# A change to a kernel

A Trainium2 kernel in Tile. Each change is traced through the code before it is run; then its result is given, and at the end why.

## The inputs

The reference program's inputs, by name, type and shape:

~~~text
x: float32 [32, 128, 128]
ctx_1024: float32 [32, 77, 128]
mask_1x1xSxS2_ik0: int32 [1, 1, 128, 77]
L0_xattn_W_q: float32 [128, 128]
L0_xattn_b_q: float32 [128]
L0_xattn_W_k: float32 [128, 128]
L0_xattn_b_k: float32 [128]
L0_xattn_W_v: float32 [128, 128]
L0_xattn_b_v: float32 [128]
L0_xattn_W_o: float32 [128, 128]
L0_xattn_b_o: float32 [128]
L0_ffn_Wp: float32 [128, 128]
L0_ffn_sim_matrix: float32 [8, 128]
L0_ffn_temperature: float32 []
L0_ffn_W1: float32 [8, 128, 512]
L0_ffn_b1: float32 [8, 512]
L0_ffn_W2: float32 [8, 512, 128]
L0_ffn_b2: float32 [8, 128]
~~~

## The kernel

This version passes the check below.

~~~python
import math
from contextlib import ExitStack
import concourse.bass as bass
import concourse.tile as tile
from concourse import mybir
from concourse.masks import make_identity
from concourse._compat import with_exitstack
F32 = mybir.dt.float32
I32 = mybir.dt.int32
U32 = mybir.dt.uint32
BF16 = mybir.dt.bfloat16
AF = mybir.ActivationFunctionType
ALU = mybir.AluOpType
AX = mybir.AxisListType
PSUM = bass.MemoryType.PSUM
P = 128
NB = 32
S = 128
SK = 77
D = 128
H = 16
DK = D // H
G = 4
J = H // G
E = 8
F = 512
FC = F // P
BB = 4
NBLK = NB // BB
TB = BB * S
W = 256
WH = W // P
LIST = NB * S
NT = (2 * NB * S + E * (W - 1)) // W
EARLY = 5
NT1 = -(-(2 * EARLY * TB - E * (W - 1)) // W)
NT2 = NT - NT1
ROW = D + 1
NPART = 3 * H
SCALE = 1.0 / math.sqrt(DK)
WCOLS = F + FC * D + FC + D
AHEAD = 3
ZR = 8
FAR = 1 << 20
EPS_LN = 1e-5
EPS_L2SQ = 1e-24
NEG = -3e38
@with_exitstack
def kernel_body(
    ctx: ExitStack,
    tc: tile.TileContext,
    x: bass.AP,
    ctxT_d: bass.AP,
    mask: bass.AP,
    wqT_d: bass.AP,
    bq_d: bass.AP,
    wkT_d: bass.AP,
    bk_d: bass.AP,
    wvT_d: bass.AP,
    bv_d: bass.AP,
    woT_d: bass.AP,
    bo_d: bass.AP,
    wpT_d: bass.AP,
    sim_d: bass.AP,
    temp_d: bass.AP,
    w1_d: bass.AP,
    b1T_d: bass.AP,
    w2_d: bass.AP,
    b2T_d: bass.AP,
    out: bass.AP,
):
    nc = tc.nc
    cpool = ctx.enter_context(tc.tile_pool(name="const", bufs=1))
    keep = ctx.enter_context(tc.tile_pool(name="keep", bufs=1))
    ctx.enter_context(tc.manual_schedule())
    def const_load(shape, src, name, eng):
        t = cpool.tile(shape, F32, name=name)
        eng.dma_start(out=t, in_=src)
        return t
    wkT = const_load([D, D], wkT_d, "wkT", nc.scalar)
    wqT = const_load([D, D], wqT_d, "wqT", nc.scalar)
    bk = const_load([D, 1], bk_d, "bk", nc.scalar)
    mask_sb = cpool.tile([S, SK], I32, name="mask_sb")
    nc.scalar.dma_start(out=mask_sb, in_=mask)
    bq = const_load([D, 1], bq_d, "bq", nc.scalar)
    x2, ctxT = [], []
    def load_block():
        i = len(x2)
        x2.append(keep.tile([S, BB, D], F32, name=f"x2_{i}"))
        nc.sync.dma_start(
            out=x2[i], in_=x[i * BB : (i + 1) * BB].rearrange("b s d -> s b d")
        )
        ctxT.append(cpool.tile([D, BB * SK], F32, name=f"ctxT{i}"))
        nc.sync.dma_start(out=ctxT[i], in_=ctxT_d[:, i * BB * SK : (i + 1) * BB * SK])
    load_block()
    load_block()
    wvT = const_load([D, D], wvT_d, "wvT", nc.sync)
    ident = cpool.tile([P, P], F32, name="ident")
    make_identity(nc, ident)
    neghalf = cpool.tile([P, 2 * BB], F32, name="neghalf")
    nc.gpsimd.memset(neghalf, -0.5)
    wo = cpool.tile([P, 2, D], F32, name="wo")
    nc.gpsimd.memset(wo, 0.0)
    ones_bf = cpool.tile([P, P], BF16, name="ones_bf")
    nc.gpsimd.memset(ones_bf, 1.0)
    before = cpool.tile([P, P], BF16, name="before")
    nc.gpsimd.affine_select(
        before, ones_bf, pattern=[[1, P]], compare_op=ALU.is_gt, fill=0.0,
        base=0, channel_multiplier=-1,
    )
    sel = cpool.tile([P, H, SK], BF16, name="sel")
    nc.gpsimd.memset(sel, 0.0)
    nc.gpsimd.affine_select(
        sel, sel, pattern=[[0, H], [-1, SK]], compare_op=ALU.not_equal, fill=1.0,
        base=-NPART, channel_multiplier=1,
    )
    seen = cpool.tile([S, SK], F32, name="seen")
    nc.vector.memset(seen, NEG)
    zeros = cpool.tile([S, SK], F32, name="zeros")
    nc.vector.memset(zeros, 0.0)
    ones_k = cpool.tile([SK, SK], F32, name="ones_k")
    nc.vector.memset(ones_k, 1.0)
    warm = cpool.tile([P, 1], F32, name="warm")
    nc.scalar.activation(warm, neghalf[:, 0:1], AF.Exp)
    ident_bf = cpool.tile([P, P], BF16, name="ident_bf")
    nc.vector.tensor_copy(ident_bf, ident)
    headmask = cpool.tile([P, J], F32, name="headmask")
    nc.vector.tensor_reduce(
        headmask,
        ident.rearrange("p (g j d) -> p j g d", g=G, j=J),
        AX.XY,
        ALU.add,
    )
    lower = cpool.tile([P, 1], F32, name="lower")
    nc.vector.tensor_reduce(
        lower,
        ident.rearrange("p (m h d) -> p h m d", m=H // 2, h=2)[:, 0],
        AX.XY,
        ALU.add,
    )
    upper = cpool.tile([P, 1], F32, name="upper")
    nc.vector.tensor_scalar(upper, lower, -1.0, 1.0, op0=ALU.mult, op1=ALU.add)
    hsel = cpool.tile([NPART, H], F32, name="hsel")
    nc.vector.tensor_reduce(
        hsel, ident[:NPART, :NPART].rearrange("p (a h) -> p h a", h=H), AX.X, ALU.add
    )
    bqs = cpool.tile([D, 1], F32, name="bqs")
    def iota(shape, pattern, name, base=0, channel=0):
        t = cpool.tile(shape, F32, name=name)
        nc.gpsimd.iota(
            t, pattern=pattern, base=base, channel_multiplier=channel,
            allow_small_or_imprecise_dtypes=True,
        )
        return t
    vblks = []
    def clear_values():
        v = cpool.tile([SK, BB, H, 4 * DK], F32, name=f"vblk{len(vblks)}")
        nc.gpsimd.memset(v, 0.0)
        fields = v.rearrange("k b (a c h) e -> k b a c h e", a=2, h=2)
        for a in range(2):
            for h in range(2):
                at0 = 2 * DK * h + DK * (1 - a)
                nc.gpsimd.memset(fields[:, :, a, :, h, at0 : at0 + DK], 1.0)
        vblks.append(v)
    top = keep.tile([P, NB, 2], F32, name="top")
    run = keep.tile([P, E], F32, name="run")
    lists = nc.dram_tensor("lists", (E * LIST, ROW), F32, kind="Internal").ap()
    wall = nc.dram_tensor("wall", (E, P, WCOLS), F32, kind="Internal").ap()
    both = nc.dram_tensor("both", (2 * NB * S, D), F32, kind="Internal").ap()
    def unordered(ins, group):
        tc.declare_no_dep(ins.ins, group=group, reason="rows differ")
        tc.add_to_no_dep_group(group, ins.ins)
    def beyond(ins):
        tc.declare_no_dep(ins.ins, group="first tiles", reason="slots behind theirs")
        tc.add_to_no_dep_group("later slots", ins.ins)
    def inverse_root(pool, out, v, tag):
        n = v.shape[-1]
        nc.gpsimd.tensor_tensor(out, v, neghalf[:, :n], ALU.pow)
        t = pool.tile([P, n], F32, tag=tag, name=tag)
        nc.gpsimd.tensor_tensor(t, out, out, ALU.mult)
        nc.gpsimd.tensor_tensor(t, t, v, ALU.mult)
        nc.gpsimd.tensor_scalar(t, t, -0.5, 1.5, op0=ALU.mult, op1=ALU.add)
        nc.gpsimd.tensor_tensor(out, out, t, ALU.mult)
    att = ExitStack()
    a1 = ctx.enter_context(tc.tile_pool(name="att1", bufs=1))
    p2 = ctx.enter_context(tc.tile_pool(name="att2", bufs=2))
    p3 = ctx.enter_context(tc.tile_pool(name="att3", bufs=3))
    psum = att.enter_context(tc.tile_pool(name="psum", bufs=1, space=PSUM))
    psA01 = psum.tile([P, 2, 512], F32, name="psA01")
    psA2 = psum.tile([P, 512], F32, name="psA2")
    psA3 = psum.tile([P, 512], F32, name="psA3")
    psB01 = psum.tile([P, 2, 512], F32, name="psB01")
    psB2 = psum.tile([P, 512], F32, name="psB2")
    psB3 = psum.tile([P, 512], F32, name="psB3")
    psA = [psA01[:, 0, :], psA01[:, 1, :], psA2, psA3]
    psB = [psB01[:, 0, :], psB01[:, 1, :], psB2, psB3]
    zrow = cpool.tile([P, ZR * ROW], F32, name="zrow")
    def clear(n):
        nc.sync.dma_start(
            out=lists[n * P * ZR : (n + 1) * P * ZR, :].rearrange("(p n) c -> p (n c)", n=ZR),
            in_=zrow,
        )
    made = {}
    def load_output():
        made["woT"] = const_load([D, D], woT_d, "woT", nc.sync)
        with nc.allow_non_contiguous_dma(reason="one column"):
            made["bv"] = const_load([D, 1], bv_d.rearrange("a d -> d a"), "bv", nc.sync)
        made["bo"] = const_load([1, D], bo_d, "bo", nc.sync)
        for n in range(H):
            a, m = divmod(n, H // 2)
            nc.sync.dma_start(
                out=wo[2 * DK * m + DK * a : 2 * DK * m + DK * (a + 1), a, :],
                in_=woT_d[n * DK : (n + 1) * DK, :],
            )
    def load_gate():
        made["wpT"] = const_load([D, D], wpT_d, "wpT", nc.sync)
        made["sim"] = const_load([E, D], sim_d, "sim", nc.sync)
        made["temp"] = const_load([P, 1], temp_d.to_broadcast([P, 1]), "temp", nc.sync)
        made["b2T"] = const_load([D, E], b2T_d, "b2T", nc.sync)
    def output_bias(bank):
        nc.tensor.matmul(bank[0:1, :D], made["bv"], made["woT"], start=True, stop=True)
        bsum = a1.tile([1, D], F32, name="bsum")
        nc.vector.tensor_tensor(bsum, bank[0:1, :D], made["bo"], ALU.add)
        bparts = a1.tile([1, 3, D], BF16, name="bparts")
        rest = a1.tile([1, D], F32, name="rest")
        nc.vector.tensor_copy(bparts[:, 0, :], bsum)
        nc.vector.tensor_tensor(rest, bsum, bparts[:, 0, :], ALU.subtract)
        nc.vector.tensor_copy(bparts[:, 1, :], rest)
        nc.vector.tensor_tensor(bparts[:, 2, :], rest, bparts[:, 1, :], ALU.subtract)
        bo3 = made["bo3"] = a1.tile([3, D], BF16, name="bo3")
        nc.sync.dma_start(out=bo3, in_=bparts.rearrange("a n d -> a (n d)"))
    def expert_bias(bank):
        nc.tensor.transpose(bank[:E, :D], made["b2T"], ident)
        made["b2"] = a1.tile([E, D], F32, name="b2")
        nc.vector.tensor_copy(made["b2"], bank[:E, :D])
    def lay_out(e):
        if e < E:
            nc.sync.dma_start(out=wall[e, :, :F], in_=w1_d[e])
            nc.sync.dma_start(
                out=wall[e, :, F : F + FC * D].rearrange("p (c d) -> p c d", c=FC),
                in_=w2_d[e].rearrange("(c p) d -> p c d", p=P),
            )
            return
        with nc.allow_non_contiguous_dma(reason="a few bytes a partition, once"):
            nc.sync.dma_start(
                out=wall[:, :, F + FC * D : F + FC * D + FC].rearrange("e p c -> p e c"),
                in_=b1T_d.rearrange("p (e c) -> p e c", e=E),
            )
        nc.sync.dma_start(
            out=wall[:, :, F + FC * D + FC :],
            in_=made["b2"].unsqueeze(1).to_broadcast([E, P, D]),
        )
    def similarities():
        sq = a1.tile([E, D], F32, name="simsq")
        nc.vector.tensor_tensor(sq, made["sim"], made["sim"], ALU.mult)
        sn = a1.tile([P, 1], F32, name="simnorm")
        nc.gpsimd.memset(sn, 1.0)
        nc.vector.tensor_reduce(sn[:E], sq, AX.X, ALU.add)
        nc.vector.tensor_scalar(sn[:E], sn[:E], EPS_L2SQ, None, op0=ALU.max)
        rn = a1.tile([P, 1], F32, name="simroot")
        inverse_root(a1, rn, sn, "simroot_t")
        made["simn"] = a1.tile([E, D], F32, name="simn")
        nc.vector.tensor_scalar(made["simn"], made["sim"], rn[:E], None, op0=ALU.mult)
        rtemp = made["rtemp"] = a1.tile([P, 1], F32, name="rtemp")
        nc.vector.reciprocal(rtemp, made["temp"])
    def turn_gate(bank):
        nc.tensor.transpose(bank[:, :E], made["simn"], ident[:E, :E])
        nc.tensor.transpose(bank[:, E : E + D], made["wpT"], ident)
        made["simT"] = a1.tile([D, E], F32, name="simT")
        nc.vector.tensor_copy(made["simT"], bank[:, :E])
        made["wp"] = a1.tile([D, D], F32, name="wp")
        nc.vector.tensor_copy(made["wp"], bank[:, E : E + D])
    def join_gate(bank):
        wps = made["wps"] = a1.tile([D, D + E], F32, name="wps")
        nc.vector.tensor_copy(wps[:, :D], made["wpT"])
        nc.tensor.matmul(bank[:, :E], made["wp"], made["simT"], start=True, stop=True)
        nc.vector.tensor_copy(wps[:, D:], bank[:, :E])
    mvs, inv, shift = {}, {}, {}
    def mv_of(k):
        if k not in mvs:
            mvs[k] = p2.tile([S, 2, BB, 2], F32, tag="mv", name="mv")
        return mvs[k]
    def stats(mv, src):
        st = p3.tile([S, nc.vector.BN_STATS_DIM], F32, tag="st", name="st")
        nc.vector.bn_stats(st, src)
        nc.vector.bn_aggr(mv, st)
    def stats1(i, b):
        stats(mv_of(i - 3)[:, 1, b, :], x2[i][:, b, :])
    def roots(k):
        lo, hi = (0 if k >= 0 else BB), (2 * BB if k + 3 < NBLK else BB)
        mv = mvs[k].rearrange("s a b c -> s (a b) c")
        ve = p2.tile([P, 2 * BB], F32, tag="ve", name="ve")
        rs = p2.tile([P, 2 * BB], F32, tag="rs", name="rs")
        sh = p2.tile([P, 2 * BB], F32, tag="sh", name="sh")
        cols = slice(lo, hi)
        nc.gpsimd.tensor_scalar(ve[:, cols], mv[:, cols, 1], EPS_LN, None, op0=ALU.add)
        inverse_root(p2, rs[:, cols], ve[:, cols], "rs_t")
        nc.gpsimd.tensor_tensor(sh[:, cols], mv[:, cols, 0], rs[:, cols], ALU.mult)
        nc.gpsimd.tensor_scalar(sh[:, cols], sh[:, cols], -1.0, None, op0=ALU.mult)
        inv[k], shift[k] = rs, sh
    def normed(dst, i, b, k, second):
        c = b + (0 if second else BB)
        nc.scalar.activation(
            dst, x2[i][:, b, :], AF.Identity,
            bias=shift[k][:, c : c + 1], scale=inv[k][:, c : c + 1],
        )
    xns, xnTs, qs, ks, kblks = {}, {}, {}, {}, {}
    def norm1(i):
        xns[i] = p2.tile([S, BB, D], F32, tag="xn", name="xn")
        for b in range(BB):
            normed(xns[i][:, b, :], i, b, i - 3, False)
    def turn1(i, bank):
        for b in range(BB):
            nc.tensor.transpose(bank[:, b * S : (b + 1) * S], xns[i][:, b, :], ident)
        xnTs[i] = p2.tile([D, TB], F32, tag="xnT", name="xnT")
        nc.scalar.copy(xnTs[i], bank)
    def project_q(i, bank):
        nc.tensor.matmul(bank, wqT, xnTs[i], start=True, stop=True)
        qs[i] = p2.tile([D, TB], F32, tag="q", name="q")
        nc.scalar.activation(qs[i], bank, AF.Identity, bias=bqs, scale=SCALE)
    def project_k(i, bank):
        nc.tensor.matmul(bank[:, : BB * SK], wkT, ctxT[i], start=True, stop=True)
        ks[i] = p2.tile([D, BB, SK], F32, tag="k", name="k")
        nc.scalar.activation(
            ks[i].rearrange("d b k -> d (b k)"), bank[:, : BB * SK], AF.Identity, bias=bk
        )
    def spread_k(i):
        kblks[i] = p2.tile([D, BB, J, SK], F32, tag="kblk", name="kblk")
        for j in range(J):
            nc.scalar.activation(
                kblks[i][:, :, j, :], ks[i], AF.Copy, scale=headmask[:, j : j + 1]
            )
    def project_v(i, bank):
        for b in range(BB):
            nc.tensor.matmul(
                bank[:SK, b * D : (b + 1) * D], ctxT[i][:, b * SK : (b + 1) * SK], wvT,
                start=True, stop=True,
            )
        src = bank[:SK].rearrange("k (b a c h d) -> k b a c h d", b=BB, a=2, h=2, d=DK)
        dst = vblks[i % 2].rearrange("k b (a c h) e -> k b a c h e", a=2, h=2)
        for a in range(2):
            for h in range(2):
                at0 = 2 * DK * h + DK * a
                nc.scalar.copy(
                    dst[:, :, a, :, h, at0 : at0 + DK], src[:, :, a, :, h, :]
                )
    mxs, parts, pTs, cTs, sums = {}, {}, {}, {}, {}
    def maxima(t):
        i, b = divmod(t, BB)
        for g in range(G):
            nc.tensor.matmul(
                psA[g][:, : J * SK], ident_bf, maskq.rearrange("s j k -> s (j k)"),
                start=True, stop=False,
            )
        for g in range(G):
            rows = slice(32 * g, 32 * g + 32)
            nc.tensor.matmul(
                psA[g][:, : J * SK],
                qs[i][rows, b * S : (b + 1) * S],
                kblks[i][rows, b].rearrange("d j k -> d (j k)"),
                start=False, stop=True,
            )
        mxs[t] = p3.tile([S, H], F32, tag="mx", name="mx")
        nc.vector.tensor_reduce(
            mxs[t][:, : 2 * J].rearrange("s (g j) -> s g j", g=2),
            psA01[:, :, : J * SK].rearrange("s g (j k) -> s g j k", j=J),
            AX.X, ALU.max,
        )
        for g in (2, 3):
            nc.vector.tensor_reduce(
                mxs[t][:, g * J : (g + 1) * J],
                psA[g][:, : J * SK].rearrange("s (j k) -> s j k", j=J),
                AX.X, ALU.max,
            )
    def split(t):
        p = p3.tile([S, 3, H], BF16, tag="parts", name="parts")
        r = p3.tile([S, H], F32, tag="rest", name="rest_m")
        nc.gpsimd.tensor_copy(p[:, 0, :], mxs[t])
        nc.gpsimd.tensor_tensor(r, mxs[t], p[:, 0, :], ALU.subtract)
        nc.gpsimd.tensor_copy(p[:, 1, :], r)
        nc.gpsimd.tensor_tensor(p[:, 2, :], r, p[:, 1, :], ALU.subtract)
        parts[t] = p
    def turn_parts(t):
        nc.tensor.matmul(
            psA[3][:NPART, :S], parts[t].rearrange("s n h -> s (n h)"), ident_bf,
            start=True, stop=True,
        )
        nc.scalar.copy(adds[t % 3][:NPART], psA[3][:NPART, :S])
    def exponentials(t):
        i, b = divmod(t, BB)
        for j in range(J):
            for g in range(G):
                rows = slice(32 * g, 32 * g + 32)
                nc.tensor.matmul(
                    psB[g][:SK, j * S : (j + 1) * S],
                    kblks[i][rows, b, j, :],
                    qs[i][rows, b * S : (b + 1) * S],
                    start=(j == 0), stop=False,
                )
        for g in range(G):
            for j in range(J):
                nc.tensor.matmul(
                    psB[g][:SK, j * S : (j + 1) * S], sel[: NPART + SK, g * J + j, :],
                    adds[t % 3], start=False, stop=(j == J - 1),
                )
        pTs[t] = p2.tile([SK, H, S], F32, tag="pT", name="pT")
        nc.scalar.activation(
            pTs[t][:, : 2 * J, :].rearrange("k (g j) s -> k g (j s)", g=2),
            psB01[:SK], AF.Exp,
        )
        for g in (2, 3):
            nc.scalar.activation(
                pTs[t][:, g * J : (g + 1) * J, :].rearrange("k j s -> k (j s)"),
                psB[g][:SK], AF.Exp,
            )
    def context(t):
        i, b = divmod(t, BB)
        pc = psB[0][:, : 2 * S].rearrange("p (a s) -> p a s", a=2)
        for a in range(2):
            for h in range(2):
                for c in range(4):
                    n = a * (H // 2) + 2 * c + h
                    sums[t] = nc.tensor.matmul(
                        pc[32 * c : 32 * c + 32, a, :], vblks[i % 2][:, b, n, :],
                        pTs[t][:, n, :], start=(h == 0), stop=(h == 1),
                    )
        dn = p2.tile([P, S], F32, tag="dn", name="dn")
        nc.scalar.activation(dn, pc[:, 0, :], AF.Copy, scale=upper)
        nc.vector.scalar_tensor_tensor(
            dn, pc[:, 1, :], lower, dn, op0=ALU.mult, op1=ALU.add
        )
        nc.vector.reciprocal(dn, dn)
        rd = p2.tile([P, S], F32, tag="rd", name="rd")
        nc.vector.stream_shuffle(rd, dn, [p ^ DK for p in range(32)])
        cTs[t] = p2.tile([P, 2, S], F32, tag="cT", name="cT")
        nc.vector.tensor_tensor(
            cTs[t], pc, rd.unsqueeze(1).to_broadcast([P, 2, S]), ALU.mult
        )
    def output(t):
        i, b = divmod(t, BB)
        po = psA[1][:, :D]
        nc.tensor.matmul(po, ones_bf[:3, :], made["bo3"], start=True, stop=False)
        for a in range(2):
            nc.tensor.matmul(
                po, cTs[t][:, a, :], wo[:, a, :], start=False, stop=(a == 1)
            )
        nc.vector.tensor_tensor(x2[i][:, b, :], po, x2[i][:, b, :], ALU.add)
        stats(mv_of(i)[:, 0, b, :], x2[i][:, b, :])
    rows, xn2Ts, nsqs, gates, hots, picks, places, slots = ({} for _ in range(8))
    def norm2(k):
        rows[k] = p2.tile([P, 2, BB, ROW], F32, tag="rows", name="rows")
        nc.gpsimd.iota(
            rows[k][:, :, :, D : D + 1].bitcast(I32),
            pattern=[[1, 2], [2 * S, BB], [0, 1]],
            base=2 * S * BB * k, channel_multiplier=2,
        )
        for b in range(BB):
            normed(rows[k][:, 0, b, :D], k, b, k, True)
        nc.scalar.copy(rows[k][:, 1, :, :D], rows[k][:, 0, :, :D])
    def turn2(k, bank):
        for b in range(BB):
            nc.tensor.transpose(bank[:, b * S : (b + 1) * S], rows[k][:, 0, b, :D], ident)
        xn2Ts[k] = p2.tile([D, TB], F32, tag="xn2T", name="xn2T")
        nc.scalar.copy(xn2Ts[k], bank)
    def project_gate(k, h, bank):
        if h == 0:
            nsqs[k] = p2.tile([P, BB], F32, tag="nsq", name="nsq")
            gates[k] = p2.tile([P, BB, E], F32, tag="gate", name="gate")
        pp = bank[:, : 2 * (D + E)].rearrange("s (b e) -> s b e", b=2)
        for b in range(2):
            c = 2 * h + b
            nc.tensor.matmul(
                pp[:, b, :], xn2Ts[k][:, c * S : (c + 1) * S], made["wps"], start=True, stop=True
            )
        for b in range(2):
            junk = p2.tile([S, D], F32, tag="junk", name="junk")
            nc.scalar.activation(
                junk, pp[:, b, :D], AF.Square,
                accum_out=nsqs[k][:, 2 * h + b : 2 * h + b + 1],
            )
        nc.vector.tensor_copy(gates[k][:, 2 * h : 2 * h + 2, :], pp[:, :, D:])
    def gate_scale(k):
        nsq, gate = nsqs[k], gates[k]
        nc.gpsimd.tensor_scalar(nsq, nsq, EPS_L2SQ, None, op0=ALU.max)
        rn = p2.tile([P, BB], F32, tag="rn", name="rn")
        inverse_root(p2, rn, nsq, "rn_t")
        nc.gpsimd.tensor_scalar(rn, rn, made["rtemp"], None, op0=ALU.mult)
        nc.gpsimd.tensor_tensor(
            gate, gate, rn.unsqueeze(2).to_broadcast([P, BB, E]), ALU.mult
        )
    def choose(k):
        gate = gates[k]
        best = p2.tile([P, BB, E], F32, tag="best", name="best")
        at = p2.tile([P, BB, E], U32, tag="at", name="at")
        for b in range(BB):
            nc.vector.max(best[:, b, :], gate[:, b, :])
            nc.vector.max_index(at[:, b, :], best[:, b, :], gate[:, b, :])
        nc.vector.tensor_copy(top[:, k * BB : (k + 1) * BB, :], best[:, :, 0:2])
        atf = p2.tile([P, BB, 2], F32, tag="atf", name="atf")
        nc.vector.tensor_copy(atf, at[:, :, 0:2])
        hot = p2.tile([P, BB, 2, E], F32, tag="hot", name="hot")
        nc.vector.tensor_tensor(
            hot.rearrange("p b k e -> p (b k) e"),
            made["iota_e"].unsqueeze(1).to_broadcast([P, 2 * BB, E]),
            atf.rearrange("p b k -> p (b k)").unsqueeze(2).to_broadcast([P, 2 * BB, E]),
            ALU.is_equal,
        )
        pick = p2.tile([P, BB, E], BF16, tag="pick", name="pick")
        nc.vector.tensor_tensor(pick, hot[:, :, 0, :], hot[:, :, 1, :], ALU.max)
        hots[k], picks[k] = hot, pick
    def count(k, bank):
        pick = picks[k]
        before_ps, all_ps = bank[:, : BB * E], bank[:, 256 : 256 + E]
        nc.tensor.matmul(
            before_ps, before, pick.rearrange("p b e -> p (b e)"), start=True, stop=False
        )
        for b in range(BB - 1):
            nc.tensor.matmul(
                before_ps[:, (b + 1) * E :].rearrange("p (n e) -> p n e", e=E),
                ones_bf,
                pick[:, b : b + 1, :].to_broadcast([P, BB - 1 - b, E]),
                start=False, stop=(b == BB - 2),
            )
        for b in range(BB):
            nc.tensor.matmul(
                all_ps, ones_bf, pick[:, b, :], start=(b == 0), stop=(b == BB - 1)
            )
        places[k] = p2.tile([P, BB, E], F32, tag="place", name="place")
        nc.vector.tensor_tensor(
            places[k],
            before_ps.rearrange("p (b e) -> p b e", e=E),
            run.unsqueeze(1).to_broadcast([P, BB, E]),
            ALU.add,
        )
        nc.vector.tensor_tensor(run, all_ps, run, ALU.add)
    def slot_of(k):
        hot = hots[k]
        for n in range(2):
            nc.gpsimd.tensor_tensor(hot[:, :, n, :], hot[:, :, n, :], places[k], ALU.mult)
        slotf = p2.tile([P, BB, 2], F32, tag="slotf", name="slotf")
        nc.vector.tensor_reduce(
            slotf.rearrange("p b k -> p (b k)"),
            hot.rearrange("p b k e -> p (b k) e"), AX.X, ALU.add,
        )
        slots[k] = p2.tile([P, BB, 2], U32, tag="slot", name="slot")
        nc.vector.tensor_scalar(slots[k], slotf, float(FAR), None, op0=ALU.add)
    def send(k, lo, hi, after=None):
        for n in range(lo, hi):
            b, c = divmod(n, 2)
            ins = nc.gpsimd.indirect_dma_start(
                out=lists,
                out_offset=bass.IndirectOffsetOnAxis(ap=slots[k][:, b, c : c + 1], axis=0),
                in_=rows[k][:, c, b, :],
                in_offset=None,
                bounds_check=E * LIST - 1,
                oob_is_err=False,
            )
            unordered(ins, "lists")
            if k >= EARLY:
                beyond(ins)
            if after is not None and n == lo:
                tc.add_manual_dep(
                    ins.ins, after.ins.name,
                    mybir.DependencyInfo(
                        mybir.DependencyClass.Sync, mybir.DependencyReason.SCHED_ONLY
                    ),
                    reason="not beside the value product",
                )
    project_k(0, psB[2])
    nc.vector.tensor_scalar(bqs, bq, SCALE, None, op0=ALU.mult)
    for b in range(BB):
        stats1(0, b)
    roots(-3)
    spread_k(0)
    nc.vector.copy_predicated(seen, mask_sb, zeros)
    maskq = cpool.tile([S, J, SK], BF16, name="maskq")
    nc.vector.tensor_copy(maskq, seen.unsqueeze(1).to_broadcast([S, J, SK]))
    nc.tensor.transpose(psA[0][:SK, :S], seen, ident)
    seenT = a1.tile([SK, S], F32, name="seenT")
    nc.vector.tensor_copy(seenT, psA[0][:SK, :S])
    vis = a1.tile([SK, S], F32, name="vis")
    nc.vector.tensor_scalar(vis, seenT, -1.0, None, op0=ALU.is_ge)
    nc.tensor.matmul(psA[1][:SK, :S], ones_k, vis, start=True, stop=True)
    xns[0] = p2.tile([S, BB, D], F32, tag="xn", name="xn")
    for b in range(BB):
        nc.vector.tensor_scalar(
            xns[0][:, b, :], x2[0][:, b, :],
            inv[-3][:, BB + b : BB + b + 1], shift[-3][:, BB + b : BB + b + 1],
            op0=ALU.mult, op1=ALU.add,
        )
    turn1(0, psB[0])
    project_q(0, psB[1])
    nc.vector.tensor_scalar(
        sel[:NPART], hsel.unsqueeze(2).to_broadcast([NPART, H, SK]), -1.0, None,
        op0=ALU.mult,
    )
    nc.vector.reciprocal(vis, psA[1][:SK, :S])
    maskT = a1.tile([SK, S], BF16, name="maskT")
    nc.vector.scalar_tensor_tensor(
        maskT, vis, 0.0, seenT, op0=ALU.mult, op1=ALU.add
    )
    adds = []
    for n in range(3):
        m = a1.tile([NPART + SK, S], BF16, name=f"adds{n}")
        nc.sync.dma_start(out=m[NPART:], in_=maskT)
        adds.append(m)
    for b in range(BB):
        stats1(1, b)
    clear_values()
    project_v(0, psB[3])
    load_block()
    load_output()
    tb = ctx.enter_context(tc.tile_pool(name="tab", bufs=1))
    taken = tb.tile([P, E], F32, name="taken")
    upto = tb.tile([P, E, E], F32, name="upto")
    where, voids = [], []
    def set_up():
        made["iota_e"] = iota([P, E], [[1, E]], "iota_e")
        made["iota_t"] = iota([P, NT2], [[1, NT2]], "iota_t")
        made["iota_w"] = iota([P, WH], [[P, WH]], "iota_w", channel=1)
        made["begin"] = iota([P, E], [[LIST, E]], "begin", base=-FAR)
        nc.vector.tensor_copy(run, made["begin"])
        nc.vector.tensor_tensor(
            upto,
            made["iota_e"].unsqueeze(1).to_broadcast([P, E, E]),
            made["iota_e"].unsqueeze(2).to_broadcast([P, E, E]),
            ALU.is_le,
        )
    def table(name, nt, rest):
        def new(shape, what, dtype=F32):
            return tb.tile(shape, dtype, name=what + name)
        def by_tile(t):
            return t.unsqueeze(2).to_broadcast([P, nt, E])
        def by_expert(t):
            return t.unsqueeze(1).to_broadcast([P, nt, E])
        count = new([P, E], "count")
        nc.vector.tensor_tensor(count, run, made["begin"], ALU.subtract)
        yield
        whole_i = new([P, E], "whole_i", I32)
        nc.vector.tensor_scalar(
            whole_i, count, float(W - 1 if rest else 0), None, op0=ALU.add
        )
        yield
        nc.vector.tensor_scalar(
            whole_i, whole_i, int(math.log2(W)), None, op0=ALU.arith_shift_right
        )
        yield
        tiles = new([P, E], "tiles")
        nc.vector.tensor_copy(tiles, whole_i)
        yield
        if rest:
            nc.vector.tensor_tensor(tiles, tiles, taken, ALU.subtract)
            yield
        to = new([P, E, E], "to")
        nc.vector.tensor_tensor(
            to, upto, tiles.unsqueeze(1).to_broadcast([P, E, E]), ALU.mult
        )
        yield
        cum = new([P, E], "cum")
        nc.vector.tensor_reduce(cum, to, AX.X, ALU.add)
        yield
        past = new([P, nt, E], "past")
        nc.vector.tensor_tensor(
            past, by_expert(cum), by_tile(made["iota_t"][:, :nt]), ALU.is_le
        )
        yield
        of = new([P, nt], "of")
        nc.vector.tensor_reduce(of, past, AX.X, ALU.add)
        yield
        nc.vector.tensor_tensor(past, past, by_expert(tiles), ALU.mult)
        yield
        skip = new([P, nt], "skip")
        nc.vector.tensor_reduce(skip, past, AX.X, ALU.add)
        yield
        nc.vector.tensor_tensor(skip, made["iota_t"][:, :nt], skip, ALU.subtract)
        yield
        w = new([P, nt, 2], "where", I32)
        if rest:
            own = new([P, nt, E], "own")
            nc.vector.tensor_tensor(own, by_expert(made["iota_e"]), by_tile(of), ALU.is_equal)
            yield
            has = new([P, nt, E], "has")
            nc.vector.tensor_tensor(has, own, by_expert(count), ALU.mult)
            yield
            left = new([P, nt], "left")
            nc.vector.tensor_reduce(left, has, AX.X, ALU.add)
            yield
            nc.vector.tensor_tensor(own, own, by_expert(taken), ALU.mult)
            yield
            before_it = new([P, nt], "before_it")
            nc.vector.tensor_reduce(before_it, own, AX.X, ALU.add)
            yield
            nc.vector.tensor_tensor(skip, skip, before_it, ALU.add)
            yield
            nc.vector.scalar_tensor_tensor(
                skip, of, float(E), skip, op0=ALU.is_lt, op1=ALU.mult
            )
            yield
            nc.vector.tensor_scalar(of, of, float(E - 1), None, op0=ALU.min)
            yield
            nc.vector.scalar_tensor_tensor(
                left, skip, -float(W), left, op0=ALU.mult, op1=ALU.add
            )
            yield
        else:
            nc.vector.tensor_tensor(taken, cum, tiles, ALU.subtract)
            yield
            nc.vector.tensor_scalar(
                taken, taken, -1.0, float(nt), op0=ALU.mult, op1=ALU.add
            )
            yield
            nc.vector.tensor_scalar(taken, taken, 0.0, None, op0=ALU.max)
            yield
            nc.vector.tensor_tensor(taken, taken, tiles, ALU.min)
            yield
        nc.vector.tensor_copy(w[:, :, 0], of)
        yield
        nc.vector.tensor_scalar(skip, skip, float(W), None, op0=ALU.mult)
        yield
        nc.vector.scalar_tensor_tensor(
            w[:, :, 1], of, float(LIST), skip, op0=ALU.mult, op1=ALU.add
        )
        where.extend(w[:, t, :] for t in range(nt))
        yield
        if rest:
            void = new([P, nt, WH], "void")
            nc.vector.tensor_tensor(
                void,
                left.unsqueeze(2).to_broadcast([P, nt, WH]),
                made["iota_w"].unsqueeze(1).to_broadcast([P, nt, WH]),
                ALU.is_le,
            )
            yield
            voidi = new([P, nt, WH], "voidi", I32)
            nc.vector.tensor_scalar(voidi, void, float(FAR), None, op0=ALU.mult)
            voids.extend(voidi[:, t, :] for t in range(nt))
            yield
    def go_on(steps, n=None):
        for at, _ in enumerate(steps):
            if at + 1 == n:
                return
    w_pool = ctx.enter_context(tc.tile_pool(name="weights", bufs=AHEAD + 1))
    x_pool = ctx.enter_context(tc.tile_pool(name="slots", bufs=AHEAD + 1))
    h_pool = ctx.enter_context(tc.tile_pool(name="h", bufs=3))
    f3 = ctx.enter_context(tc.tile_pool(name="ffn3", bufs=3))
    y_pool = ctx.enter_context(tc.tile_pool(name="y", bufs=12))
    fetched, turned_rows, hidden, goes, ys = {}, {}, {}, {}, {}
    def fetch(t):
        e = nc.values_load(
            where[t][0:1, 0:1], engines=[mybir.EngineType.SP], min_val=0, max_val=E - 1
        )
        s0 = nc.values_load(
            where[t][0:1, 1:2], engines=[mybir.EngineType.SP],
            min_val=0, max_val=E * LIST - W,
        )
        xt = x_pool.tile([P, WH, ROW], F32, tag="xt", name="xt")
        ins = nc.sync.dma_start(
            out=xt, in_=lists[bass.ds(s0, W), :].rearrange("(h p) c -> p h c", p=P)
        )
        if t < NT1:
            tc.declare_no_dep(ins.ins, group="later slots", reason="slots before theirs")
            tc.add_to_no_dep_group("first tiles", ins.ins)
        w = w_pool.tile([P, WCOLS], F32, tag="w", name="w")
        nc.sync.dma_start(
            out=w, in_=wall[bass.ds(e, 1)].rearrange("a p c -> p (a c)")
        )
        fetched[t] = xt, w
    def turn(t):
        px = ps_x.tile([D, WH, P], F32, tag="px", name="px")
        for h in range(WH):
            nc.tensor.transpose(px[:, h, :], fetched[t][0][:, h, :D], ident)
        xT = f3.tile([D, W], F32, tag="xT", name="xT")
        nc.vector.tensor_copy(xT, px.rearrange("d h p -> d (h p)"))
        turned_rows[t] = xT
    def destination(t):
        to = y_pool.tile([P, WH], I32, tag="to", name="to")
        nc.vector.tensor_scalar(
            to, fetched[t][0][:, :, D].bitcast(I32), 2 * NB * S - 1, None,
            op0=ALU.bitwise_and,
        )
        if t >= NT1:
            nc.vector.tensor_tensor(to, to, voids[t - NT1], ALU.bitwise_or)
        goes[t] = to
    def first_product(t, c):
        w = fetched[t][1]
        ph = ps_h.tile([P, W], F32, tag="ph", name="ph")
        nc.tensor.matmul(
            ph, w[:, c * P : (c + 1) * P], turned_rows[t], start=True, stop=True
        )
        nc.scalar.activation(
            hidden[t][:, c, :], ph, AF.Gelu,
            bias=w[:, F + FC * D + c : F + FC * D + c + 1],
        )
    def second_product(t, h, c, py):
        w = fetched[t][1]
        nc.tensor.matmul(
            py[:, h, :],
            hidden[t][:, c, h * P : (h + 1) * P],
            w[:, F + c * D : F + (c + 1) * D],
            start=(c == 0), stop=(c == FC - 1),
        )
    def results(t, py):
        ys[t] = y_pool.tile([P, WH, D], F32, tag="y", name="y")
        nc.vector.tensor_tensor(
            ys[t], py,
            fetched[t][1][:, F + FC * D + FC :].unsqueeze(1).to_broadcast([P, WH, D]),
            ALU.add,
        )
    def scatter(t, h):
        ins = nc.gpsimd.indirect_dma_start(
            out=both,
            out_offset=bass.IndirectOffsetOnAxis(
                ap=goes[t][:, h : h + 1].bitcast(U32), axis=0
            ),
            in_=ys[t][:, h, :],
            in_offset=None,
            bounds_check=2 * NB * S - 1,
            oob_is_err=False,
        )
        unordered(ins, "both")
    table1 = table("1", NT1, False)
    table2 = table("2", NT2, True)
    for t in range(NB + 3):
        i, r = divmod(t, BB)
        k = i - 2
        def block(n):
            return 0 <= n < NBLK
        if r == 0 and block(k):
            norm2(k)
        if r == 1 and block(i + 1):
            norm1(i + 1)
        if r == 3 and block(i + 1):
            spread_k(i + 1)
        if r > 0 and block(k - 1):
            send(k - 1, 3 * (r - 1), min(3 * r, 8), sums.get(t - 3))
        if t < NB:
            maxima(t)
            split(t)
        if r == 0 and block(k - 1):
            slot_of(k - 1)
        if r in (1, 2) and block(i + 2):
            for b in (0, 1):
                stats1(i + 2, 2 * (r - 1) + b)
        if r == 2 and block(k):
            gate_scale(k)
        if r == 3:
            if i - 1 in mvs:
                roots(i - 1)
            if block(k):
                choose(k)
        if t > 0:
            for n in range(4 * t - 4, min(4 * t, E * LIST // (P * ZR))):
                clear(n)
        if 0 <= t - 1 < NB:
            exponentials(t - 1)
        if t == 0:
            roots(-2)
            clear_values()
            load_gate()
            load_block()
            nc.gpsimd.memset(zrow, 0.0)
        if t == 1:
            output_bias(psA2)
            load_block()
            set_up()
        if 2 <= t <= 4:
            load_block()
        if t == 3:
            expert_bias(psA2)
            similarities()
        if t == 4:
            turn_gate(psA2)
        if t == 5:
            join_gate(psA2)
        if 0 <= t - 9 <= E:
            lay_out(t - 9)
        if r == 0 and block(k):
            turn2(k, psA2)
        if r == 1 and block(k):
            project_gate(k, 0, psA2)
        if r == 2 and block(i + 1):
            project_q(i + 1, psA2)
        if 0 <= t - 3 < NB:
            output(t - 3)
        if t < NB:
            turn_parts(t)
        if 0 <= t - 2 < NB:
            context(t - 2)
        if r == 1 and block(i + 1):
            turn1(i + 1, psB2)
        if r == 1 and block(k):
            project_gate(k, 1, psB3)
        if r == 2 and block(i + 1):
            project_k(i + 1, psB2)
        if r == 3 and block(i + 1):
            project_v(i + 1, psB2)
        if r == 3 and block(k):
            count(k, psB3)
        if t >= (EARLY + 2) * BB:
            go_on(table1, 4)
    go_on(table1)
    for t in range(AHEAD):
        fetch(t)
    att.close()
    ps_x = ctx.enter_context(tc.tile_pool(name="ps_x", bufs=1, space=PSUM))
    ps_h = ctx.enter_context(tc.tile_pool(name="ps_h", bufs=4, space=PSUM))
    ps_y = ctx.enter_context(tc.tile_pool(name="ps_y", bufs=2, space=PSUM))
    ps_g = ctx.enter_context(tc.tile_pool(name="ps_g", bufs=1, space=PSUM))
    lent = ps_g.tile([P, 512], F32, name="lent")
    k = NBLK - 1
    turn(0)
    held = []
    for t in range(NT + 1):
        if t == 0:
            send(k - 2, 6, 8)
            roots(k)
            choose(k - 1)
        if t == 1:
            norm2(k)
            slot_of(k - 1)
        if t == 2:
            turn2(k, lent)
        if t == 3:
            project_gate(k, 0, lent)
        if t == 4:
            gate_scale(k)
        if 1 <= t <= 4:
            send(k - 1, 2 * t - 2, 2 * t)
        if t == 5:
            choose(k)
        if t == 6:
            slot_of(k)
        if 6 <= t <= 9:
            send(k, 2 * t - 12, 2 * t - 10)
        if t + AHEAD < NT:
            fetch(t + AHEAD)
        if t < NT:
            destination(t)
            hidden[t] = h_pool.tile([P, FC, W], F32, tag="hT", name="hT")
        if t > 0:
            py = ps_y.tile([P, WH, D], F32, tag="py", name="py")
        for c in range(FC):
            if t < NT:
                first_product(t, c)
            if c == 1 and t + 1 < NT:
                turn(t + 1)
            if t > 0:
                for n in range(c * WH, (c + 1) * WH):
                    second_product(t - 1, n // FC, n % FC, py)
        if t == 0:
            count(k - 1, lent)
        if t == 3:
            project_gate(k, 1, lent)
        if t == 5:
            count(k, lent)
        if t > 0:
            results(t - 1, py)
            held += [(t - 1, h) for h in range(WH)]
        if t == 5 or t > 9:
            for n in range(len(held) if t == NT else 2 + (t > 9 and t % 2)):
                if held:
                    scatter(*held.pop(0))
        if 6 <= t <= 9:
            go_on(table2, 9 if t < 9 else None)
    prob = keep.tile([P, 2, NB], F32, name="prob")
    nc.vector.tensor_tensor(prob[:, 1, :], top[:, :, 1], top[:, :, 0], ALU.subtract)
    nc.scalar.activation(prob[:, 1, :], prob[:, 1, :], AF.Exp)
    nc.vector.tensor_scalar(prob[:, 0, :], prob[:, 1, :], 1.0, None, op0=ALU.add)
    nc.vector.reciprocal(prob[:, 0, :], prob[:, 0, :])
    nc.vector.tensor_tensor(prob[:, 1, :], prob[:, 1, :], prob[:, 0, :], ALU.mult)
    for i in range(NBLK):
        yb = f3.tile([S, BB, 2, D], F32, tag="yb", name="yb")
        nc.sync.dma_start(
            out=yb.rearrange("p b k d -> p b (k d)"),
            in_=both[2 * TB * i : 2 * TB * (i + 1), :].rearrange(
                "(b p k) d -> p b (k d)", p=S, k=2
            ),
        )
        o = f3.tile([S, BB, D], F32, tag="o", name="o")
        for b in range(BB):
            n = i * BB + b
            nc.vector.scalar_tensor_tensor(
                o[:, b, :], yb[:, b, 0, :], prob[:, 0, n : n + 1], x2[i][:, b, :],
                op0=ALU.mult, op1=ALU.add,
            )
            nc.vector.scalar_tensor_tensor(
                o[:, b, :], yb[:, b, 1, :], prob[:, 1, n : n + 1], o[:, b, :],
                op0=ALU.mult, op1=ALU.add,
            )
        nc.scalar.dma_start(
            out=out[i * BB : (i + 1) * BB].rearrange("b s d -> s b d"), in_=o
        )
def kernel(**inputs):
    import numpy as _np
    import concourse.bacc as _bacc
    import concourse.tile as _tile
    from concourse import mybir as _mybir
    from concourse.bass_utils import run_bass_kernel_spmd as _run
    a = {k: _np.asarray(v) for k, v in inputs.items()}
    att, ffn = "L0_xattn_", "L0_ffn_"
    laid = {
        "x": a["x"],
        "ctxT": a["ctx_1024"].transpose(2, 0, 1).reshape(D, NB * SK),
        "mask": a["mask_1x1xSxS2_ik0"].reshape(S, SK),
        "wqT": a[att + "W_q"].T,
        "bq": a[att + "b_q"].reshape(D, 1),
        "wkT": a[att + "W_k"].T,
        "bk": a[att + "b_k"].reshape(D, 1),
        "wvT": a[att + "W_v"].T,
        "bv": a[att + "b_v"].reshape(1, D),
        "woT": a[att + "W_o"].T,
        "bo": a[att + "b_o"].reshape(1, D),
        "wpT": a[ffn + "Wp"].T,
        "sim": a[ffn + "sim_matrix"],
        "temp": a[ffn + "temperature"].reshape(1, 1),
        "w1": a[ffn + "W1"],
        "b1T": a[ffn + "b1"].reshape(E * FC, P).T,
        "w2": a[ffn + "W2"],
        "b2T": a[ffn + "b2"].T,
    }
    nc = _bacc.Bacc("TRN2", target_bir_lowering=False, num_devices=1)
    arrays, args = {}, []
    for name, v in laid.items():
        v = _np.ascontiguousarray(v)
        arrays[f"in_{name}_dram"] = v
        args.append(
            nc.dram_tensor(
                f"in_{name}_dram", v.shape, _mybir.dt.from_np(v.dtype), kind="ExternalInput"
            ).ap()
        )
    args.append(
        nc.dram_tensor("out_0_dram", (NB, S, D), _mybir.dt.float32, kind="ExternalOutput").ap()
    )
    with _tile.TileContext(nc) as tc:
        kernel_body(tc, *args)
    r = _run(nc, [arrays], core_ids=[0])
    return r.results[0]["out_0_dram"]
~~~

## The check

Each version is built for the chip and then run in the instruction-level simulator with its race detector on. The run must end, and the outputs must be finite and agree with the reference within bounds. A version can fail by a data race, a semaphore race, a deadlock, NaN or inf, wrong values, a read of memory that it has not written, or a refusal by the build. The simulator fills memory that was never written with NaN and refuses most reads of bytes that still belong to an earlier tile. Tile gives a tile its slot at its first write; tiles of one tag take their slots in the order in which the code first writes them, while other ready work may be reordered; a deadlock over slots is found when the kernel is built. The race detector takes semaphore waits and drains, with what follows from them, as order. Queue order serves between TensorE's matmuls and transposes, except in the row-tile case below; on another engine it does not order a compute instruction's write after an earlier compute instruction's read, whatever the distance. It also counts as data races, when nothing orders them, two engines on one PSUM bank and 32-partition quadrant, reads included; two matmuls from different row tiles of one tiling mode into one bank and quadrant; and two Pool instructions in which different Q7 cores both read or both write the same 16 partitions, the cores being counted from each operand's start partition. A wait on an engine's compute instruction covers its earlier compute instructions. Most reads of SBUF or PSUM bytes last written under another tensor's name are refused, padding included.

## Change 1, to the kernel above

~~~diff
--- before.py
+++ after.py
@@ -173,6 +173,15 @@
     def beyond(ins):
         tc.declare_no_dep(ins.ins, group="first tiles", reason="slots behind theirs")
         tc.add_to_no_dep_group("later slots", ins.ins)
+    def behind(ins, product):
+        if product is not None:
+            tc.add_manual_dep(
+                ins.ins, product.ins.name,
+                mybir.DependencyInfo(
+                    mybir.DependencyClass.Sync, mybir.DependencyReason.SCHED_ONLY
+                ),
+                reason="in step with TensorE",
+            )
     def inverse_root(pool, out, v, tag):
         n = v.shape[-1]
         nc.gpsimd.tensor_tensor(out, v, neghalf[:, :n], ALU.pow)
@@ -344,7 +353,7 @@
                 nc.scalar.copy(
                     dst[:, :, a, :, h, at0 : at0 + DK], src[:, :, a, :, h, :]
                 )
-    mxs, parts, pTs, cTs, sums = {}, {}, {}, {}, {}
+    mxs, parts, pTs, cTs, sums, quotients = ({} for _ in range(6))
     def maxima(t):
         i, b = divmod(t, BB)
         for g in range(G):
@@ -424,17 +433,22 @@
                         pc[32 * c : 32 * c + 32, a, :], vblks[i % 2][:, b, n, :],
                         pTs[t][:, n, :], start=(h == 0), stop=(h == 1),
                     )
+        cs = p2.tile([P, 2, S], F32, tag="cs", name="cs")
+        nc.scalar.copy(cs, pc)
         dn = p2.tile([P, S], F32, tag="dn", name="dn")
-        nc.scalar.activation(dn, pc[:, 0, :], AF.Copy, scale=upper)
+        nc.vector.tensor_scalar(dn, cs[:, 0, :], upper, None, op0=ALU.mult)
         nc.vector.scalar_tensor_tensor(
-            dn, pc[:, 1, :], lower, dn, op0=ALU.mult, op1=ALU.add
+            dn, cs[:, 1, :], lower, dn, op0=ALU.mult, op1=ALU.add
         )
         nc.vector.reciprocal(dn, dn)
+        quotients[t] = cs, dn
+    def divide(t):
+        cs, dn = quotients[t]
         rd = p2.tile([P, S], F32, tag="rd", name="rd")
         nc.vector.stream_shuffle(rd, dn, [p ^ DK for p in range(32)])
         cTs[t] = p2.tile([P, 2, S], F32, tag="cT", name="cT")
         nc.vector.tensor_tensor(
-            cTs[t], pc, rd.unsqueeze(1).to_broadcast([P, 2, S]), ALU.mult
+            cTs[t], cs, rd.unsqueeze(1).to_broadcast([P, 2, S]), ALU.mult
         )
     def output(t):
         i, b = divmod(t, BB)
@@ -558,14 +572,8 @@
             unordered(ins, "lists")
             if k >= EARLY:
                 beyond(ins)
-            if after is not None and n == lo:
-                tc.add_manual_dep(
-                    ins.ins, after.ins.name,
-                    mybir.DependencyInfo(
-                        mybir.DependencyClass.Sync, mybir.DependencyReason.SCHED_ONLY
-                    ),
-                    reason="not beside the value product",
-                )
+            if n == lo:
+                behind(ins, after)
     project_k(0, psB[2])
     nc.vector.tensor_scalar(bqs, bq, SCALE, None, op0=ALU.mult)
     for b in range(BB):
@@ -744,6 +752,7 @@
     h_pool = ctx.enter_context(tc.tile_pool(name="h", bufs=3))
     f3 = ctx.enter_context(tc.tile_pool(name="ffn3", bufs=3))
     y_pool = ctx.enter_context(tc.tile_pool(name="y", bufs=12))
+    l_pool = ctx.enter_context(tc.tile_pool(name="last", bufs=6))
     fetched, turned_rows, hidden, goes, ys = {}, {}, {}, {}, {}
     def fetch(t):
         e = nc.values_load(
@@ -793,7 +802,7 @@
         )
     def second_product(t, h, c, py):
         w = fetched[t][1]
-        nc.tensor.matmul(
+        return nc.tensor.matmul(
             py[:, h, :],
             hidden[t][:, c, h * P : (h + 1) * P],
             w[:, F + c * D : F + (c + 1) * D],
@@ -806,7 +815,7 @@
             fetched[t][1][:, F + FC * D + FC :].unsqueeze(1).to_broadcast([P, WH, D]),
             ALU.add,
         )
-    def scatter(t, h):
+    def scatter(t, h, after):
         ins = nc.gpsimd.indirect_dma_start(
             out=both,
             out_offset=bass.IndirectOffsetOnAxis(
@@ -818,6 +827,7 @@
             oob_is_err=False,
         )
         unordered(ins, "both")
+        behind(ins, after)
     table1 = table("1", NT1, False)
     table2 = table("2", NT2, True)
     for t in range(NB + 3):
@@ -896,6 +906,8 @@
             project_v(i + 1, psB2)
         if r == 3 and block(k):
             count(k, psB3)
+        if 0 <= t - 2 < NB:
+            divide(t - 2)
         if t >= (EARLY + 2) * BB:
             go_on(table1, 4)
     go_on(table1)
@@ -910,9 +922,10 @@
     k = NBLK - 1
     turn(0)
     held = []
+    last = None
     for t in range(NT + 1):
         if t == 0:
-            send(k - 2, 6, 8)
+            send(k - 2, 6, 8, sums[NB - 1])
             roots(k)
             choose(k - 1)
         if t == 1:
@@ -925,13 +938,13 @@
         if t == 4:
             gate_scale(k)
         if 1 <= t <= 4:
-            send(k - 1, 2 * t - 2, 2 * t)
+            send(k - 1, 2 * t - 2, 2 * t, last)
         if t == 5:
             choose(k)
         if t == 6:
             slot_of(k)
         if 6 <= t <= 9:
-            send(k, 2 * t - 12, 2 * t - 10)
+            send(k, 2 * t - 12, 2 * t - 10, last)
         if t + AHEAD < NT:
             fetch(t + AHEAD)
         if t < NT:
@@ -946,7 +959,7 @@
                 turn(t + 1)
             if t > 0:
                 for n in range(c * WH, (c + 1) * WH):
-                    second_product(t - 1, n // FC, n % FC, py)
+                    last = second_product(t - 1, n // FC, n % FC, py)
         if t == 0:
             count(k - 1, lent)
         if t == 3:
@@ -957,39 +970,44 @@
             results(t - 1, py)
             held += [(t - 1, h) for h in range(WH)]
         if t == 5 or t > 9:
-            for n in range(len(held) if t == NT else 2 + (t > 9 and t % 2)):
+            for n in range(len(held) if t == NT else 2 + (t > 9 and t % 3 > 0)):
                 if held:
-                    scatter(*held.pop(0))
+                    scatter(*held.pop(0), last if n == 0 else None)
         if 6 <= t <= 9:
             go_on(table2, 9 if t < 9 else None)
-    prob = keep.tile([P, 2, NB], F32, name="prob")
-    nc.vector.tensor_tensor(prob[:, 1, :], top[:, :, 1], top[:, :, 0], ALU.subtract)
-    nc.scalar.activation(prob[:, 1, :], prob[:, 1, :], AF.Exp)
-    nc.vector.tensor_scalar(prob[:, 0, :], prob[:, 1, :], 1.0, None, op0=ALU.add)
-    nc.vector.reciprocal(prob[:, 0, :], prob[:, 0, :])
-    nc.vector.tensor_tensor(prob[:, 1, :], prob[:, 1, :], prob[:, 0, :], ALU.mult)
-    for i in range(NBLK):
-        yb = f3.tile([S, BB, 2, D], F32, tag="yb", name="yb")
-        nc.sync.dma_start(
-            out=yb.rearrange("p b k d -> p b (k d)"),
-            in_=both[2 * TB * i : 2 * TB * (i + 1), :].rearrange(
-                "(b p k) d -> p b (k d)", p=S, k=2
-            ),
-        )
-        o = f3.tile([S, BB, D], F32, tag="o", name="o")
-        for b in range(BB):
-            n = i * BB + b
-            nc.vector.scalar_tensor_tensor(
-                o[:, b, :], yb[:, b, 0, :], prob[:, 0, n : n + 1], x2[i][:, b, :],
-                op0=ALU.mult, op1=ALU.add,
-            )
-            nc.vector.scalar_tensor_tensor(
-                o[:, b, :], yb[:, b, 1, :], prob[:, 1, n : n + 1], o[:, b, :],
-                op0=ALU.mult, op1=ALU.add,
-            )
-        nc.scalar.dma_start(
-            out=out[i * BB : (i + 1) * BB].rearrange("b s d -> s b d"), in_=o
-        )
+        prob = keep.tile([P, 2, NB], F32, name="prob")
+        nc.vector.tensor_tensor(prob[:, 1, :], top[:, :, 1], top[:, :, 0], ALU.subtract)
+        nc.scalar.activation(prob[:, 1, :], prob[:, 1, :], AF.Exp)
+        nc.vector.tensor_scalar(prob[:, 0, :], prob[:, 1, :], 1.0, None, op0=ALU.add)
+        nc.vector.reciprocal(prob[:, 0, :], prob[:, 0, :])
+        nc.vector.tensor_tensor(prob[:, 1, :], prob[:, 1, :], prob[:, 0, :], ALU.mult)
+        results_of = []
+        for i in range(NBLK):
+            yb = l_pool.tile([S, BB, 2, D], F32, tag="yb", name="yb")
+            nc.sync.dma_start(
+                out=yb.rearrange("p b k d -> p b (k d)"),
+                in_=both[2 * TB * i : 2 * TB * (i + 1), :].rearrange(
+                    "(b p k) d -> p b (k d)", p=S, k=2
+                ),
+            )
+            results_of.append(yb)
+        for i in range(NBLK):
+            yb = results_of[i]
+            for b in range(BB):
+                n = i * BB + b
+                nc.scalar.activation(
+                    yb[:, b, 0, :], yb[:, b, 0, :], AF.Copy, scale=prob[:, 0, n : n + 1]
+                )
+            for b in range(BB):
+                n = i * BB + b
+                nc.vector.scalar_tensor_tensor(
+                    yb[:, b, 0, :], yb[:, b, 1, :], prob[:, 1, n : n + 1], yb[:, b, 0, :],
+                    op0=ALU.mult, op1=ALU.add,
+                )
+            nc.vector.tensor_tensor(x2[i], x2[i], yb[:, :, 0, :], ALU.add)
+            nc.sync.dma_start(
+                out=out[i * BB : (i + 1) * BB].rearrange("b s d -> s b d"), in_=x2[i]
+            )
 def kernel(**inputs):
     import numpy as _np
     import concourse.bacc as _bacc
~~~

### Trace

**Step 1. The hunks in order.**
- `behind(ins, product)`: a new helper that adds a Sync/SCHED_ONLY edge when `product` is not None.
- `quotients` joins the dictionaries.
- `context`: a new tag `cs` in `p2` (`[P, 2, S]` F32, 1024 B, two slots). ACT copies `pc` (psB01's first bank) into it, and VectorE then reads `cs` instead of `pc`. The shuffle and product move to `divide(t)`.
- `send`: the inline edge becomes `behind(ins, after)` for `n == lo`.
- New pool `last`, six slots.
- `second_product` returns its matmul; `scatter` takes `after`.
- Block loop: `divide(t - 2)` after `count`.
- Tail loop: `last = None` before it; `send` and `scatter` get a product; three scatters when `t % 3 > 0` past t = 9.
- The closing block (`prob`, the `yb` loads, the weighted sums, the stores): new tag `yb` in `last`; `o` is gone; sums go into `x2[i]`; stores move from ACT to SP. Its indentation goes from four to eight columns.

**Step 2. `context` and `divide`.** Does anything read `pc` after its bank is reused? `nc.scalar.copy(cs, pc)` is now the only reader. The next writer of psB[0] is `exponentials(t-1)` of the next trip, an ordinary tracked write after read. `upper` and `lower` are `[P, 1]` SBUF scalars written before the block loop. `cs`, `dn` and `rd` all start at partition 0, so the two SBUF inputs share a quadrant. `divide(t - 2)` in trip t makes `cTs[t-2]`, which `output(t - 3)` reads in trip t+1. First trip: t = 2 divides 0, t = 3 outputs 0. Last: t = 33 divides 31, t = 34 outputs 31. `cs` and `dn` live within one trip with two slots each. This part holds.

**Step 3. Edges from products.** Could an edge point forward? `sums.get(t - 3)` was made by `context(t-3)` in trip t-1. `sums[NB - 1]` was made at t = 33. In the tail, `last` is None at t = 0, and still None when the send of t = 1 is traced, so no edge is added. At t = 2 it is the last product of trip 1. The first scatter at t takes the product just traced. Every edge points backward. `held` reaches ten entries at t = 5, loses two, then grows by two a trip to 16 at t = 9. The twelve slots of `y` would then look short, so count tiles: at t = 9, `results(8)` makes y8 while y0 was released by the scatters of t = 5, leaving y1 to y8, eight tiles. `to` is at most ten (1 to 9, then 10 at t = 10). Both fit in twelve. From t = 10 the drain is 3, 3, 2 (10 % 3 = 1, 11 % 3 = 2, 12 % 3 = 0), above the two added per trip.

**Step 4. Space.** Growth is 2048 B for `cs` and 24576 B for `last`, less 12288 + 6144 B from `f3`: 8192 B more. Per partition, rounded to 32 B: const 41408, keep 16928, att1 6848, att2 62976, att3 768, tab 5408, weights 18560, slots 4224, h 12288, ffn3 3072, y 12672, last 24576. The total is 209728 B. The Trainium skill's SBUF page gives about 208 KiB usable, which leaves about 3100 B. It fits on the printed tiles.

**Step 5. Which loop holds the closing block?** The lines before it are

`        if 6 <= t <= 9:`
`            go_on(table2, 9 if t < 9 else None)`
`        prob = keep.tile([P, 2, NB], F32, name="prob")`

The `if` stands at eight columns, in the body of `for t in range(NT + 1)`. `prob` stands at eight columns too. The removed lines stood at four. So the block is in the body of the loop and outside the `if`. NT = (8192 + 2040) // 256 = 39, so it is traced 40 times, for t = 0 to 39. No `if t == NT` guards it.

**Step 6. Trip t = 0.** k = 7. `choose(k - 1)` writes `top[:, 24:28, :]`. Who has written `top[:, 28:32, :]`? Only `choose(7)`, which stands under `if t == 5`. Yet the block at t = 0 runs

`nc.vector.tensor_tensor(prob[:, 1, :], top[:, :, 1], top[:, :, 0], ALU.subtract)`

over all 32 columns. Columns 28 to 31 were never written: nothing clears `top` after `keep.tile([P, NB, 2], ...)`.

The `yb` loads of the same trip read `both[2 * TB * i : 2 * TB * (i + 1), :]` for i = 0 to 7, that is all 8192 rows. `both` is an Internal DRAM tensor whose only writer is `scatter`, first called at t = 5. At t = 0 every row is unwritten. A tracked dependency cannot help, since the writers come later in the code.

**Step 7. What the rest of the trips would do.** `nc.vector.tensor_tensor(x2[i], x2[i], yb[:, :, 0, :], ALU.add)` adds into `x2` in each of 40 trips, so unwritten rows poison `x2` at t = 0 and would also be summed many times over. `norm2(7)` at t = 1 reads `x2[7]` after that add. The output could not be right even were the memory zero.

**Step 8. Slots of `yb`.** Eight loads stand before the first use and there are six slots. Does load 6 wait for ever? It waits on SP for the release of yb0. Its readers are on ACT and VectorE, and need only load 0, `prob` and `x2[0]`; none needs a later SP instruction. The passing code has the same shape in `w`: `fetch(4)` at t = 1 precedes `second_product(0, ...)` in the code, and other engines go on. In later trips `fetch` queues on SP behind the loads and stores, and those wait only on earlier work. `prob` has one slot, released by ACT and VectorE readers of the trip before. No cycle appears.

**Step 9. Races.** Loads of `both` are not in the group that `unordered(ins, "both")` names, so they stay ordered against scatters, before and after. The stores of `x2[i]` and the next trip's add are tracked as well. The ACT scaling in place and the VectorE sum over `yb` follow one another through tracked bytes.

**Step 10. Weighing.** The certain fault is the closing block inside the tail loop. On every schedule its first trip reads `both` before any scatter exists, and four columns of `top` before `choose(7)`. The build should go through, since dependencies, slots and space close. The simulator should then meet the unwritten reads first. The NaN filling would follow from the same reads, so a report as NaN is the close second; wrong values from repeated sums come last. The forecast is a read of memory never written.

Verdict before the run: it reads memory that it has not written, or goes out of bounds (chance of passing: 3 in 100).

### Result

The version produced NaN or inf.

~~~text
NonfiniteError: both has 131072 nan elements, 100%
~~~

## Trying a fix

Steps 5 and 6 found this fault. The 131072 elements that the message names in both are the 1024 rows times 128 columns of one yb load, and 100% says that no scatter had yet written any of them. The closing block has to run only in the last trip.

~~~diff
--- before.py
+++ after.py
@@ -976,4 +976,6 @@
         if 6 <= t <= 9:
             go_on(table2, 9 if t < 9 else None)
+        if t < NT:
+            continue
         prob = keep.tile([P, 2, NB], F32, name="prob")
         nc.vector.tensor_tensor(prob[:, 1, :], top[:, :, 1], top[:, :, 0], ALU.subtract)
~~~

The block ends the loop body, so the guard skips nothing else. At t = NT the list held is emptied first, and top is complete since t = 5, so every row and column read is written. Each x2[i] now gets one sum. No tile is added, so the total stays at 209728 B. The remaining risks are six yb slots for eight loads, and faults in the new context copy or product edges that the early stop hid; steps 2, 3 and 8 speak against them. Chance of passing: 87 in 100.

The patched version passed the check.

The pass confirms that one run of the closing block after the loop is correct under this check; the patched version was not run on a chip. The guard cures the fault, adds no ordering and gives up no part of the change. The product edges, `divide` and the six `yb` slots passed together, and no run tested them alone. Moving the block to four columns would serve equally.

## Why change 1 failed

The deciding rule is that tracked dependencies order a read only after writers earlier in the code. That the rule bites here rests on the code's indentation, and the report on the check's NaN fill. Before the change the block stood at four columns, so every scatter and `choose(7)` came before it. A chip would be harmed too (not run): by the code, `x2` gains stale rows before `norm2(7)` reads it, and gains again every trip.

The trace in hindsight. The cause was right, but the predicted form of the report was not. Steps 5 and 6 decided it.

Step 10 is false in "The forecast is a read of memory never written", with NaN as "the close second": the simulator did meet the unwritten read first, but reported it as NaN.

The recounts hold: NT = 10232 // 256 = 39, 40 trips, `held` at 16 after t = 9, 209728 B in all. The four unwritten columns of `top` are a second real fault, and the guard removes it too.

The patched version's pass settles, for this check, the open doubts over the product edges, the six `yb` slots and space.

To carry over. When a diff re-indents a block that follows a loop, settle which loop body now holds it, then check that each trip, the first above all, reads only memory already written, and that an update in place meant to run once does not run in every trip.
